# A change to a kernel

A Trainium2 kernel in Tile for eight cores. Each change is traced through the code before it is run; then its result is given, and at the end why.

## The inputs

From the reference program:

~~~python
kernel_name = 'mk_sandwich_d2_jaxref_r8_40702d'
~~~

The reference program's inputs, by name, type and shape, before any split over the cores:

~~~text
L0_attn_hidden_states: bfloat16 [2, 512, 256]
L0_attn_Wq: bfloat16 [256, 2048]
L0_attn_Wk: bfloat16 [256, 2048]
L0_attn_Wv: bfloat16 [256, 2048]
L0_attn_Wo: bfloat16 [2048, 256]
L0_attn_bo: bfloat16 [256]
L0_ffn_router_w: bfloat16 [256, 8]
L0_ffn_gate_w: bfloat16 [8, 256, 256]
L0_ffn_up_w: bfloat16 [8, 256, 256]
L0_ffn_down_w: bfloat16 [8, 256, 256]
L0_ffn_shared_gate_w: bfloat16 [256, 256]
L0_ffn_shared_up_w: bfloat16 [256, 256]
L0_ffn_shared_down_w: bfloat16 [256, 256]
L1_attn_Wqkv: bfloat16 [256, 384]
L1_attn_bqkv: bfloat16 [384]
L1_attn_Wo: bfloat16 [256, 256]
L1_attn_bo: bfloat16 [256]
L1_ffn_router_w: bfloat16 [256, 8]
L1_ffn_gate_w: bfloat16 [8, 256, 256]
L1_ffn_up_w: bfloat16 [8, 256, 256]
L1_ffn_down_w: bfloat16 [8, 256, 256]
L1_ffn_shared_gate_w: bfloat16 [256, 256]
L1_ffn_shared_up_w: bfloat16 [256, 256]
L1_ffn_shared_down_w: bfloat16 [256, 256]
~~~

## The kernel

This version passes the check below. Lines that stand in the diff are not repeated here, as marked.

~~~python
from concourse import mybir
import concourse.bass as bass
from contextlib import ExitStack
F32 = mybir.dt.float32
BF = mybir.dt.bfloat16
# ... lines 6 to 13 stand in the diff
        "L0_attn_hidden_states": ("core_a", None, None),
        "L0_attn_Wk": (None, hs),
# ... lines 16 to 33 stand in the diff
        SY.dma_start(out=xb[:, 0:2], in_=xr[:, 0:2])
        wkv = ct("wkv", [128, 2, 1024], BF)
# ... lines 36 to 51 stand in the diff
            SY.dma_start(out=rw[:], in_=ins[L + "_ffn_router_w"].rearrange("(k p) n -> p k n", p=128))
            w["r"] = rw
            gu = ct(L + "gu", [128, 9, 2, 2, 256], BF)
            dn = ct(L + "dn", [128, 9, 2, 256], BF)
            SY.dma_start(out=gu[:, 8, 0], in_=ins[L + "_ffn_shared_gate_w"].rearrange("(k p) n -> p k n", p=128))
            SY.dma_start(out=gu[:, 8, 1], in_=ins[L + "_ffn_shared_up_w"].rearrange("(k p) n -> p k n", p=128))
            SY.dma_start(out=dn[:, 8], in_=ins[L + "_ffn_shared_down_w"].rearrange("(k p) n -> p k n", p=128))
            for e in range(8):
                for q, nm in ((0, "gate"), (1, "up")):
                    SY.dma_start(out=gu[:, e, q], in_=ins[L + "_ffn_%s_w" % nm][e].rearrange("(k p) n -> p k n", p=128))
                if e % 2:
                    SY.dma_start(out=dn[:, e - 1:e + 1].rearrange("p e k n -> p (e k) n"),
# ... lines 64 to 101 stand in the diff
            mv = ct(nm + "mv", [128, 2], F32)
            V.bn_aggr(out=mv[:], in_=stt[:, i])
            rs = ct(nm + "rs", [128, 1], F32)
# ... lines 105 to 111 stand in the diff
                T.transpose(out=pv[:, i * 128:(i + 1) * 128], in_=s_, identity=(idn or ident)[:])
            if eng is S:
# ... lines 114 to 279 stand in the diff
            def act(e, pg):
# ... lines 281 to 453 stand in the diff
            cc.wait_inc(cc.sems[0], inc, acquire=[fall[:]])
        ov = outs[0][:].rearrange("b (t p) d -> p (b t) d", p=128)
        SY.dma_start(out=ov[:, 0:4], in_=fall[:, 0:4])
        S.dma_start(out=ov[:, 4:8], in_=fall[:, 4:8])
~~~

## The check

Each version is built for the chip and then run in the instruction-level simulator with its race detector on. The run must end, and the outputs must be finite and agree with the reference within bounds. A version can fail by a data race, a semaphore race, a deadlock, NaN or inf, wrong values, a read of memory that it has not written, or a refusal by the build. The simulator fills memory that was never written with NaN and refuses most reads of bytes that still belong to an earlier tile. Tile gives a tile its slot at its first write; tiles of one tag take their slots in the order in which the code first writes them, while other ready work may be reordered; a deadlock over slots is found when the kernel is built.

## Change 1, to the kernel above

~~~diff
--- before.py
+++ after.py
@@ -6,8 +6,10 @@
 FH = mybir.dt.float16
 ALU = mybir.AluOpType
 ACT = mybir.ActivationFunctionType
+ET = mybir.EngineType
 G = [list(range(8))]
 EPS = 1e-5
+KVS = 1.0 / 16.0
 def input_shard_spec():
     hs = ("core_b", "hbm")
     return {
@@ -16,18 +18,21 @@
         "L0_attn_Wv": (None, hs),
     }
 def kernel(tc, ins, outs):
+    with tc.manual_schedule(engines={ET.PE, ET.Activation, ET.DVE, ET.Pool}):
+        body(tc, ins, outs)
+def body(tc, ins, outs):
     nc = tc.nc
     V, S, T, P, SY = nc.vector, nc.scalar, nc.tensor, nc.gpsimd, nc.sync
     with ExitStack() as ctx:
         cst = ctx.enter_context(tc.sbuf_pool(name="cst", bufs=1))
         hp_ = ctx.enter_context(tc.sbuf_pool(name="hp", bufs=3))
-        ps = ctx.enter_context(tc.psum_pool(name="ps", bufs=3))
         def ct(name, shape, dt=FH):
             return cst.tile(shape, dt, name=name)
-        def bank(name="pa"):
-            return ps.tile([128, 1024], F32, name=name, tag="pa")
-        def small(name="pb"):
-            return ps.tile([128, 512], F32, name=name, tag="pb", bufs=2)
+        pool = {}
+        def pt_(name="pa"):
+            return pool["p"].tile([128, 512], F32, name=name, tag="r", bufs=pool["n"])
+        def keep(name):
+            return pool["p"].tile([128, 512], F32, name=name, tag="k" + name, bufs=1)
         x = ins["L0_attn_hidden_states"]
         xb = ct("xb", [128, 4, 256], BF)
         xr = x[0].rearrange("(t p) d -> p t d", p=128)
@@ -36,16 +41,12 @@
         S.dma_start(out=xb[:, 2:4], in_=xr[:, 2:4])
         SY.dma_start(out=wkv[:, :, 0:512], in_=ins["L0_attn_Wk"].rearrange("(k p) n -> p k n", p=128))
         S.dma_start(out=wkv[:, :, 512:1024], in_=ins["L0_attn_Wv"].rearrange("(k p) n -> p k n", p=128))
-        pid_s = SY.partition_id()
         pid_v = V.partition_id()
-        xo = ct("xo", [128, 256], BF)
-        SY.dma_start(out=xo[:], in_=x[0, bass.ds((pid_s % 4) * 128, 128), :])
         wq = ct("wq", [128, 2, 2048], BF)
         SY.dma_start(out=wq[:], in_=ins["L0_attn_Wq"].rearrange("(k p) n -> p k n", p=128))
         wo = ct("wo", [128, 16, 256], BF)
         SY.dma_start(out=wo[:], in_=ins["L0_attn_Wo"].rearrange("(k p) n -> p k n", p=128))
-        bo0 = ct("bo0", [1, 256], BF)
-        SY.dma_start(out=bo0[:], in_=ins["L0_attn_bo"].rearrange("(o n) -> o n", o=1))
+        brow = ct("brow", [128, 896], BF)
         def load_ffn(L):
             w = {}
             rw = ct(L + "rwb", [128, 2, 8], BF)
@@ -64,38 +65,40 @@
                                  in_=ins[L + "_ffn_down_w"][e - 1:e + 1].rearrange("e (k p) n -> p (e k) n", p=128))
             w["gu"], w["dn"] = gu, dn
             return w
-        W0 = load_ffn("L0")
-        wqkv = ct("wqkv", [128, 2, 384], BF)
-        SY.dma_start(out=wqkv[:], in_=ins["L1_attn_Wqkv"].rearrange("(k p) n -> p k n", p=128))
-        brow = ct("brow", [1, 384], BF)
-        SY.dma_start(out=brow[:], in_=ins["L1_attn_bqkv"].rearrange("(o n) -> o n", o=1))
-        bo1 = ct("bo1", [1, 256], BF)
-        SY.dma_start(out=bo1[:], in_=ins["L1_attn_bo"].rearrange("(o n) -> o n", o=1))
-        wop = ct("wop", [128, 4, 256], BF)
-        W1 = None
         zer = ct("zer", [128, 512], BF)
         V.memset(zer[:], 0.0)
-        mhalf = ct("mhalf", [128, 8], F32)
-        V.memset(mhalf[:], -0.5)
-        onesr = ct("onesr", [1, 128], BF)
-        V.memset(onesr[:], 1.0)
-        stt = ct("stt", [128, 12, 2, 6], F32)
-        V.memset(stt[:, :, 1, :], 0.0)
-        V.memset(stt[:, :, 1, 2:3], 256 * EPS)
         identf = ct("identf", [128, 128], F32)
         P.memset(identf[:], 0.0)
         P.affine_select(out=identf[:], in_=identf[:], compare_op=ALU.not_equal, fill=1.0, base=0,
                         pattern=[[-1, 128]], channel_multiplier=1)
+        junk = ct("junk", [128, 8], F32)
+        S.activation(out=junk[:], in_=zer[:, 0:8], func=ACT.Silu)
+        mhalf = ct("mhalf", [128, 8], F32)
+        V.memset(mhalf[:], -0.5)
+        phalf = ct("phalf", [128, 1], F32)
+        V.memset(phalf[:], 0.5)
+        stt = ct("stt", [128, 13, 2, 6], F32)
+        V.memset(stt[:, :, 1, :], 0.0)
+        V.memset(stt[:, :, 1, 2:3], 256 * EPS)
+        va = ct("va", [128, 4, 4, 2, 65])
+        V.memset(va[:, :, :, :, 64:65], 1.0)
         ident = ct("ident", [128, 128])
         V.tensor_copy(ident[:], identf[:])
+        hident = ct("hident", [128, 128])
+        P.memset(brow[:], 0.0)
+        iota8 = ct("iota8", [128, 8], F32)
+        P.iota(iota8[:], pattern=[[1, 8]], base=0, channel_multiplier=0, allow_small_or_imprecise_dtypes=True)
+        stA = ExitStack()
+        pool["p"] = stA.enter_context(tc.psum_pool(name="psA", bufs=1))
+        pool["n"] = 6
         def warm(n, dep=None, cols=512):
-            pt = bank("warm")
+            w = pool["p"].tile([128, 512], F32, name="warm", tag="w", bufs=1)
             for i in range(n):
-                T.matmul(out=pt[0:128 if dep is None else dep.shape[1], 0:cols], lhsT=zer[:, 0:128] if dep is None else dep,
+                T.matmul(out=w[0:128 if dep is None else dep.shape[1], 0:cols], lhsT=zer[:, 0:128] if dep is None else dep,
                          rhs=zer[:, 0:cols], start=True, stop=True)
-        warm(12)
+        warm(11)
         si = [0]
-        def ln_stats(src, nm):
+        def ln_stats(src, nm, pw=True):
             i = si[0]
             si[0] += 1
             V.bn_stats(out=stt[:, i, 0, :], in_=src)
@@ -105,7 +108,7 @@
             P.tensor_tensor(out=rs[:], in0=mv[:, 1:2], in1=mhalf[:, 0:1], op=ALU.pow)
             return mv, rs
         def transp(dst, src_tiles, eng, nm, dt=FH, idn=None):
-            pt = small("pt" + nm)
+            pt = pt_("pt" + nm)
             pv = pt[:].bitcast(dt) if dt != F32 else pt[:]
             n = len(src_tiles)
             for i, s_ in enumerate(src_tiles):
@@ -114,166 +117,229 @@
                 S.copy(out=dst, in_=pv[:, 0:n * 128])
             else:
                 V.tensor_copy(dst, pv[:, 0:n * 128])
-        mvA = ct("mvA", [128, 5, 2], F32)
-        rsA = ct("rsA", [128, 5], F32)
-        xn = ct("xn", [128, 5, 256])
-        xT = ct("xT", [128, 5, 2, 128])
-        def stats_a(t):
-            src = xb[:, t] if t < 4 else xo[:]
-            V.bn_stats(out=stt[:, si[0], 0, :], in_=src)
+        own = pid_v % 4
+        b4 = (pid_v // 4) * 4
+        mvA = ct("mvA", [128, 4, 2], F32)
+        rsA = ct("rsA", [128, 4], F32)
+        xn = ct("xn", [128, 4, 256])
+        xT = ct("xT", [128, 4, 2, 128])
+        for t in range(4):
+            V.bn_stats(out=stt[:, si[0], 0, :], in_=xb[:, t])
             V.bn_aggr(out=mvA[:, t], in_=stt[:, si[0]])
             si[0] += 1
-            V.tensor_scalar(out=xn[:, t], in0=src, scalar1=mvA[:, t, 0:1], scalar2=None, op0=ALU.subtract)
-        for t in range(4):
-            stats_a(t)
+            V.tensor_scalar(out=xn[:, t], in0=xb[:, t], scalar1=mvA[:, t, 0:1], scalar2=None, op0=ALU.subtract)
             if t % 2:
                 P.tensor_tensor(out=rsA[:, t - 1:t + 1], in0=mvA[:, t - 1:t + 1, 1], in1=mhalf[:, 0:2], op=ALU.pow)
-            transp(xT[:, t].rearrange("p k n -> p (k n)"), [xn[:, t, 0:128], xn[:, t, 128:256]],
-                   S if t % 2 else V, "A%d" % t)
         ka = ct("ka", [128, 4, 512])
-        va = ct("va", [128, 4, 4, 2, 65])
-        V.memset(va[:, :, :, :, 64:65], 1.0)
-        pkk = ps.tile([128, 1024], F32, name="pkk", tag="pa")
+        pkk = [keep("pkk0"), keep("pkk1")]
+        pool["n"] = 5
+        def trA(t):
+            transp(xT[:, t].rearrange("p k n -> p (k n)"), [xn[:, t, 0:128], xn[:, t, 128:256]], S, "A%d" % t)
+        def kvproj(t):
+            pk, pv = pt_("pk"), pt_("pv")
+            for c, p in enumerate((pk, pv)):
+                for dk in range(2):
+                    T.matmul(out=p[:], lhsT=xT[:, t, dk], rhs=wkv[:, dk, c * 512:(c + 1) * 512], start=dk == 0, stop=dk == 1)
+            S.activation(out=ka[:, t], in_=pk[:], func=ACT.Relu, scale=rsA[:, t:t + 1])
+            V.tensor_scalar(out=va[:, t, :, :, 0:64], in0=pv[:].rearrange("p (h a w) -> p h a w", a=2, w=64),
+                            scalar1=rsA[:, t:t + 1], scalar2=None, op0=ALU.mult)
         def kvmm(t):
             for h in range(4):
-                o0 = (h // 2) * 512 + (h % 2) * 130
-                T.matmul(out=pkk[:, o0:o0 + 130], lhsT=ka[:, t, h * 128:(h + 1) * 128],
+                T.matmul(out=pkk[h // 2][:, (h % 2) * 130:(h % 2) * 130 + 130], lhsT=ka[:, t, h * 128:(h + 1) * 128],
                          rhs=va[:, t, h].rearrange("p a w -> p (a w)"),
                          start=(t == 0 and h % 2 == 0), stop=t == 3, skip_group_check=True)
-        for t in range(4):
-            pk = bank("pkv")
-            for c in range(2):
-                for dk in range(2):
-                    T.matmul(out=pk[:, c * 512:(c + 1) * 512], lhsT=xT[:, t, dk], rhs=wkv[:, dk, c * 512:(c + 1) * 512],
-                             start=dk == 0, stop=dk == 1)
-            S.activation(out=ka[:, t], in_=pk[:, 0:512], func=ACT.Relu, scale=rsA[:, t:t + 1])
-            V.tensor_scalar(out=va[:, t, :, :, 0:64], in0=pk[:, 512:1024].rearrange("p (h a w) -> p h a w", a=2, w=64),
-                            scalar1=rsA[:, t:t + 1], scalar2=None, op0=ALU.mult)
-            if t:
-                kvmm(t - 1)
+        trA(0)
+        trA(1)
+        warm(2)
+        trA(2)
+        kvproj(0)
+        trA(3)
+        kvproj(1)
+        kvmm(0)
+        kvproj(2)
+        kvmm(1)
+        kvproj(3)
+        kvmm(2)
+        xTo = ct("xTo", [128, 256])
+        V.tensor_copy(xTo[:], xT[:, bass.ds(own, 1)].rearrange("p s k n -> p (s k n)"))
         kvmm(3)
-        pay = ct("pay", [128, 4, 65], BF)
-        kvall = ct("kvall", [128, 8, 260], BF)
-        for hh in range(2):
-            for b in range(2):
-                src = pkk[64 * hh:64 * hh + 64, b * 512:b * 512 + 260].rearrange("p (h w) -> p h w", w=130)[:, :, 65 * hh:65 * hh + 65]
+        pay = ct("pay", [128, 4, 65])
+        kvall = ct("kvall", [128, 8, 260])
+        for b in range(2):
+            for hh in range(2):
+                src = pkk[b][64 * hh:64 * hh + 64, 0:260].rearrange("p (h w) -> p h w", w=130)[:, :, 65 * hh:65 * hh + 65]
+                dst = pay[64 * hh:64 * hh + 64, 2 * b:2 * b + 2]
                 if b == 0:
-                    V.tensor_copy(pay[64 * hh:64 * hh + 64, 2 * b:2 * b + 2], src)
+                    V.tensor_scalar(out=dst, in0=src, scalar1=KVS, scalar2=None, op0=ALU.mult)
                 else:
-                    S.copy(out=pay[64 * hh:64 * hh + 64, 2 * b:2 * b + 2], in_=src)
+                    S.mul(out=dst, in_=src, mul=KVS)
         with tc.collective(replica_groups=G, shared_outs=[kvall[:]], sems=1) as cc:
             inc = cc.remote_dma_broadcast_einops(kvall[:], pay[:].rearrange("p h w -> p (h w)"),
                                                  remote_sem=cc.sems[0], repeat="R p f -> S p R f")
             cc.wait_inc(cc.sems[0], inc, acquire=[kvall[:]])
-        stats_a(4)
-        P.tensor_tensor(out=rsA[:, 4:5], in0=mvA[:, 4:5, 1], in1=mhalf[:, 0:1], op=ALU.pow)
-        V.tensor_scalar(out=xn[:, 4], in0=xn[:, 4], scalar1=rsA[:, 4:5], scalar2=None, op0=ALU.mult)
-        transp(xT[:, 4].rearrange("p k n -> p (k n)"), [xn[:, 4, 0:128], xn[:, 4, 128:256]], S, "A4")
         qT = ct("qT", [128, 16, 128])
-        for hq in range(2):
-            pq = bank("pq")
-            for i in range(8):
-                c = hq * 8 + i
+        for i in range(4):
+            pq = pt_("pq")
+            for k in range(4):
+                c = i * 4 + k
                 for dk in range(2):
-                    T.matmul(out=pq[:, i * 128:(i + 1) * 128], lhsT=wq[:, dk, c * 128:(c + 1) * 128], rhs=xT[:, 4, dk],
-                             start=dk == 0, stop=dk == 1)
-            for i in range(2):
-                dst = qT[:, hq * 8 + 4 * i:hq * 8 + 4 * i + 4].rearrange("p a b -> p (a b)")
-                if i:
-                    V.tensor_scalar(out=dst, in0=pq[:, 512:1024], scalar1=0.0, scalar2=None, op0=ALU.max)
-                else:
-                    S.activation(out=dst, in_=pq[:, 0:512], func=ACT.Relu)
-        kvb = ct("kvb", [128, 16, 128], BF)
-        ksb = ct("ksb", [128, 16, 2], BF)
-        P.memset(kvb[:], 0.0)
-        P.memset(ksb[:], 0.0)
-        b4 = (pid_v // 4) * 4
-        warm(8, qT[:, 15])
+                    T.matmul(out=pq[:, k * 128:(k + 1) * 128], lhsT=wq[:, dk, c * 128:(c + 1) * 128],
+                             rhs=xTo[:, dk * 128:dk * 128 + 128], start=dk == 0, stop=dk == 1)
+            dst = qT[:, 4 * i:4 * i + 4].rearrange("p a b -> p (a b)")
+            if i % 2:
+                V.tensor_scalar(out=dst, in0=pq[:], scalar1=0.0, scalar2=None, op0=ALU.max)
+            else:
+                S.activation(out=dst, in_=pq[:], func=ACT.Relu)
+        xo = ct("xo", [128, 256], BF)
+        V.tensor_copy(xo[:], xb[:, bass.ds(own, 1)].rearrange("p s n -> p (s n)"))
+        clipA = ct("clipA", [128, 1], F32)
+        V.tensor_copy(clipA[:], mvA[:, bass.ds(own, 1), 1:2].rearrange("p s n -> p (s n)"))
+        P.tensor_tensor(out=clipA[:], in0=clipA[:], in1=phalf[:], op=ALU.pow)
+        P.tensor_scalar(out=clipA[:], in0=clipA[:], scalar1=1e-6 * KVS, scalar2=None, op0=ALU.mult)
+        V.tensor_scalar(out=hident[:], in0=identf[:], scalar1=0.5, scalar2=None, op0=ALU.mult)
+        SY.dma_start(out=brow[0:1, 0:256], in_=ins["L0_attn_bo"].rearrange("(o n) -> o n", o=1))
+        SY.dma_start(out=brow[0:1, 256:640], in_=ins["L1_attn_bqkv"].rearrange("(o n) -> o n", o=1))
+        SY.dma_start(out=brow[0:1, 640:896], in_=ins["L1_attn_bo"].rearrange("(o n) -> o n", o=1))
+        W0 = load_ffn("L0")
+        wqkv = ct("wqkv", [128, 2, 384], BF)
+        SY.dma_start(out=wqkv[:], in_=ins["L1_attn_Wqkv"].rearrange("(k p) n -> p k n", p=128))
+        wo1 = ct("wo1", [128, 2, 256], BF)
+        SY.dma_start(out=wo1[:], in_=ins["L1_attn_Wo"].rearrange("(k p) n -> p k n", p=128))
+        W1 = load_ffn("L1")
+        e0 = ct("e0", [128, 128], BF)
+        P.memset(e0[:], 0.0)
+        P.memset(e0[0:1], 1.0)
+        wqp = ct("wqp", [128, 2, 2, 4, 128], BF)
+        wkp = ct("wkp", [128, 2, 2, 128], BF)
+        bqp = ct("bqp", [128, 2, 4, 128], BF)
+        bkp = ct("bkp", [128, 2, 128], BF)
+        for t_ in (wqp, wkp, bqp, bkp):
+            P.memset(t_[:], 0.0)
+        onesm = ct("onesm", [128, 128], F32)
+        V.memset(onesm[:], 1.0 / 256)
+        rwf = {}
+        def prep_router(L, W):
+            r0 = ct(L + "rw0", [128, 2, 8], F32)
+            V.tensor_copy(r0[:], W["r"][:])
+            pr = pt_("pr")
+            for dk in range(2):
+                T.matmul(out=pr[:, 0:8], lhsT=onesm[:], rhs=r0[:, dk], start=dk == 0, stop=dk == 1)
+            rwf[L] = ct(L + "rwf", [128, 2, 8], F32)
+            for dk in range(2):
+                V.tensor_tensor(out=rwf[L][:, dk], in0=r0[:, dk], in1=pr[:, 0:8], op=ALU.subtract)
+        prep_router("L0", W0)
+        prep_router("L1", W1)
+        warm(6)
+        kvs = ct("kvs", [128, 16, 65])
+        V.tensor_copy(kvs[:].rearrange("p h w -> p (h w)"), kvall[:, bass.ds(b4, 4)].rearrange("p s f -> p (s f)"))
+        for dk in range(2):
+            for v in range(2):
+                P.tensor_copy(wqp[:, dk, v].rearrange("p r (j d) -> p r j d", d=32)[:, :, :, 0:8],
+                              wqkv[:, dk, 0:256].rearrange("p (j v r d) -> p v r j d", v=2, r=4, d=8)[:, v])
+                P.tensor_copy(wkp[:, dk, v].rearrange("p (j d) -> p j d", d=32)[:, :, 0:8],
+                              wqkv[:, dk, 256:320].rearrange("p (j v d) -> p v j d", v=2, d=8)[:, v])
+        for v in range(2):
+            P.tensor_copy(bqp[0:1, v].rearrange("p r (j d) -> p r j d", d=32)[:, :, :, 0:8],
+                          brow[0:1, 256:512].rearrange("p (j v r d) -> p v r j d", v=2, r=4, d=8)[:, v])
+            P.tensor_copy(bkp[0:1, v].rearrange("p (j d) -> p j d", d=32)[:, :, 0:8],
+                          brow[0:1, 512:576].rearrange("p (j v d) -> p v j d", v=2, d=8)[:, v])
+        pn = [pt_("pn0"), pt_("pn1")]
+        for c in range(16):
+            for hh in range(2):
+                sl = slice(64 * hh, 64 * hh + 64)
+                T.matmul(out=pn[hh][:, c:c + 1], lhsT=qT[sl, c], rhs=kvs[sl, c, 64:65], start=True, stop=True)
+        nrm = ct("nrm", [128, 2, 16], F32)
         for hh in range(2):
-            sl = slice(64 * hh, 64 * hh + 64)
-            src = kvall[sl, bass.ds(b4, 4)].rearrange("p s (h w) -> p (s h) w", w=65)
-            V.tensor_copy(ksb[sl, :, hh:hh + 1], src[:, :, 64:65])
-        for hh in range(2):
-            sl = slice(64 * hh, 64 * hh + 64)
-            src = kvall[sl, bass.ds(b4, 4)].rearrange("p s (h w) -> p (s h) w", w=65)
-            V.tensor_copy(kvb[sl, :, 64 * hh:64 * hh + 64], src[:, :, 0:64])
-        pn = small("pn")
-        for c in range(16):
-            T.matmul(out=pn[:, 2 * c:2 * c + 2], lhsT=qT[:, c], rhs=ksb[:, c], start=True, stop=True)
-        nrm = ct("nrm", [128, 32], F32)
-        V.tensor_scalar(out=nrm[:], in0=pn[:, 0:32], scalar1=1e-6, scalar2=None, op0=ALU.max)
+            V.tensor_scalar(out=nrm[:, hh], in0=pn[hh][:, 0:16], scalar1=clipA[:], scalar2=None, op0=ALU.max)
         V.reciprocal(nrm[:], nrm[:])
-        on = ct("on", [128, 16, 128])
+        on = ct("on", [128, 16, 2, 64])
         oT = ct("oT", [128, 16, 128])
+        pool["n"] = 5
+        pos = {}
         for q2 in range(2):
-            po = bank("po")
+            pos[q2] = [pt_("po"), pt_("po")]
             for i in range(8):
                 c = q2 * 8 + i
-                T.matmul(out=po[:, i * 128:(i + 1) * 128], lhsT=qT[:, c], rhs=kvb[:, c], start=True, stop=True)
-            for i in range(2):
-                c0 = q2 * 8 + i * 4
-                if q2 == 1 and i == 1:
-                    for h in range(8):
-                        S.activation(out=on[:, c0:c0 + 4].rearrange("p a (b w) -> p (a b) w", w=64)[:, h],
-                                     in_=po[:, i * 512 + h * 64:i * 512 + h * 64 + 64], func=ACT.Copy,
-                                     scale=nrm[:, 2 * c0 + h:2 * c0 + h + 1])
+                for hh in range(2):
+                    sl = slice(64 * hh, 64 * hh + 64)
+                    T.matmul(out=pos[q2][hh][:, i * 64:(i + 1) * 64], lhsT=qT[sl, c], rhs=kvs[sl, c, 0:64], start=True, stop=True)
+            for hh in range(2):
+                V.tensor_tensor(out=on[:, q2 * 8:q2 * 8 + 8, hh],
+                                in0=pos[q2][hh][:].rearrange("p (h w) -> p h w", w=64),
+                                in1=nrm[:, hh, q2 * 8:q2 * 8 + 8].unsqueeze(2).to_broadcast([128, 8, 64]), op=ALU.mult)
+        pw = keep("pkk0")
+        T.matmul(out=pw[:, 0:256], lhsT=e0[:], rhs=brow[:, 0:256], start=True, stop=False)
+        warm(2)
+        for c8 in range(2):
+            pts = []
+            for h_ in range(2):
+                pt = pt_("ptO")
+                pv = pt[:, 0:256].bitcast(FH)
+                for i in range(4):
+                    T.transpose(out=pv[:, i * 128:(i + 1) * 128], in_=on[:, c8 * 8 + h_ * 4 + i].rearrange("p a b -> p (a b)"), identity=ident[:])
+                dst = oT[:, c8 * 8 + h_ * 4:c8 * 8 + h_ * 4 + 4].rearrange("p a b -> p (a b)")
+                if c8 == 1 and h_ == 1:
+                    V.tensor_copy(dst, pv)
                 else:
-                    V.tensor_tensor(out=on[:, c0:c0 + 4].rearrange("p a (b w) -> p (a b) w", w=64),
-                                    in0=po[:, i * 512:(i + 1) * 512].rearrange("p (h w) -> p h w", w=64),
-                                    in1=nrm[:, 2 * c0:2 * c0 + 8].unsqueeze(2).to_broadcast([128, 8, 64]), op=ALU.mult)
-        pw = small("pwA")
-        T.matmul(out=pw[:, 0:256], lhsT=onesr[:], rhs=bo0[:], start=True, stop=False)
-        for c4 in range(4):
-            pt = bank("ptO")
-            pv = pt[:, 0:256].bitcast(FH)
-            for i in range(4):
-                T.transpose(out=pv[:, i * 128:(i + 1) * 128], in_=on[:, c4 * 4 + i], identity=ident[:])
-            dst = oT[:, c4 * 4:c4 * 4 + 4].rearrange("p a b -> p (a b)")
-            S.copy(out=dst, in_=pv)
-        for c in range(16):
-            T.matmul(out=pw[:, 0:256], lhsT=oT[:, c], rhs=wo[:, c], start=False, stop=c == 15)
+                    S.copy(out=dst, in_=pv)
+            for c in range(c8 * 8, c8 * 8 + 8):
+                T.matmul(out=pw[:, 0:256], lhsT=oT[:, c], rhs=wo[:, c], start=False, stop=c == 15)
         def residual(pw_ap, xprev, nm):
             mv, rs = ln_stats(pw_ap, nm)
             xa = ct(nm + "xa", [128, 256], F32)
             V.scalar_tensor_tensor(out=xa[:], in0=pw_ap, scalar=rs[:], in1=xprev, op0=ALU.mult, op1=ALU.add)
-            nm_ = ct(nm + "nm", [128, 1], F32)
-            P.tensor_tensor(out=nm_[:], in0=mv[:, 0:1], in1=rs[:], op=ALU.mult)
             xnew = ct(nm + "x", [128, 256], F32)
-            P.tensor_scalar(out=xnew[:], in0=xa[:], scalar1=nm_[:], scalar2=None, op0=ALU.subtract)
-            return xa, xnew, mv
-        x1a, x1, mvr = residual(pw[:, 0:256], xo[:], "r0")
-        iota8 = ct("iota8", [128, 8], F32)
-        P.iota(iota8[:], pattern=[[1, 8]], base=0, channel_multiplier=0, allow_small_or_imprecise_dtypes=True)
-        esel = ct("esel", [8, 8, 128])
-        P.memset(esel[:], 0.5)
-        P.affine_select(out=esel[:], in_=esel[:], compare_op=ALU.is_equal, fill=0.0, base=0,
-                        pattern=[[-1, 8], [0, 128]], channel_multiplier=1)
-        rwf = {}
-        for L, W in (("L0", W0),):
-            rwf[L] = ct(L + "rwf", [128, 2, 8], F32)
-            P.tensor_copy(rwf[L][:], W["r"][:])
-        def moe(xin, xres, W, L, last=False):
+            def exact():
+                nm_ = ct(nm + "nm", [128, 1], F32)
+                P.tensor_tensor(out=nm_[:], in0=mv[:, 0:1], in1=rs[:], op=ALU.mult)
+                P.tensor_scalar(out=xnew[:], in0=xa[:], scalar1=nm_[:], scalar2=None, op0=ALU.subtract)
+            return xa, xnew, exact
+        def moe(xin, exact, W, L, last=False):
+            py = keep("py" + L)
+            xTf = ct(L + "xTf", [128, 2, 128], F32)
+            transp(xTf[:].rearrange("p k n -> p (k n)"), [xin[:, 0:128], xin[:, 128:256]], S, L + "f", F32, identf)
+            pl = pt_("pl")
+            for dk in range(2):
+                T.matmul(out=pl[:, 0:8], lhsT=xTf[:, dk], rhs=rwf[L][:, dk], start=dk == 0, stop=dk == 1)
             mv, rs = ln_stats(xin[:], L + "m")
-            xnf = ct(L + "xnf", [128, 256], F32)
-            V.tensor_scalar(out=xnf[:], in0=xin[:], scalar1=mv[:, 0:1], scalar2=rs[:], op0=ALU.subtract, op1=ALU.mult)
-            xTf = ct(L + "xTf", [128, 2, 128], F32)
-            transp(xTf[:].rearrange("p k n -> p (k n)"), [xnf[:, 0:128], xnf[:, 128:256]], V, L + "f", F32, identf)
+            exact()
+            xnh = ct(L + "xnh", [128, 256])
+            V.tensor_scalar(out=xnh[:], in0=xin[:], scalar1=mv[:, 0:1], scalar2=None, op0=ALU.subtract)
+            m8 = ct(L + "m8", [128, 8], F32)
+            V.max(out=m8[:], in_=pl[:, 0:8])
+            th = ct(L + "th", [128, 1], F32)
+            hrs = ct(L + "hrs", [128, 1], F32)
+            V.tensor_scalar(out=hrs[:], in0=rs[:], scalar1=0.5, scalar2=None, op0=ALU.mult)
+            S.activation(out=th[:], in_=m8[:, 0:1], func=ACT.Tanh, scale=hrs[:])
+            dr = ct(L + "dr", [128, 128])
+            V.tensor_scalar(out=dr[:], in0=ident[:], scalar1=rs[:], scalar2=None, op0=ALU.mult)
+            pxb = pt_("pxb")
+            for dk in range(2):
+                T.matmul(out=pxb[:, dk * 128:dk * 128 + 128], lhsT=xnh[:, dk * 128:dk * 128 + 128], rhs=dr[:], start=True, stop=True)
             xTb = ct(L + "xTb", [128, 2, 128])
-            S.copy(out=xTb[:], in_=xTf[:])
-            xnh = ct(L + "xnh", [128, 256])
-            P.tensor_copy(xnh[:], xnf[:])
-            pl = small("pl")
-            for dk in range(2):
-                T.matmul(out=pl[:, 0:8], lhsT=xTf[:, dk], rhs=rwf[L][:, dk], start=dk == 0, stop=dk == 1)
-            py = small("py" + L)
+            S.copy(out=xTb[:].rearrange("p k n -> p (k n)"), in_=pxb[:, 0:256])
+            dsc = ct(L + "dsc", [128, 128])
+            V.scalar_tensor_tensor(out=dsc[:], in0=dr[:], scalar=th[:], in1=dr[:], op0=ALU.mult, op1=ALU.add)
+            pxs = pt_("pxs")
+            for dk in range(2):
+                T.matmul(out=pxs[:, dk * 128:dk * 128 + 128], lhsT=xnh[:, dk * 128:dk * 128 + 128], rhs=dsc[:], start=True, stop=True)
+            xsT = ct(L + "xsT", [128, 2, 128])
+            ix = ct(L + "ix", [128, 8], mybir.dt.uint32)
+            V.max_index(out=ix[:], in_max=m8[:], in_values=pl[:, 0:8])
+            V.tensor_copy(xsT[:].rearrange("p k n -> p (k n)"), pxs[:, 0:256])
+            ixf = ct(L + "ixf", [128, 1], F32)
+            V.tensor_copy(ixf[:], ix[:, 0:1])
+            mask = ct(L + "mask", [128, 8])
+            V.tensor_scalar(out=mask[:], in0=iota8[:], scalar1=ixf[:], scalar2=None, op0=ALU.is_equal)
+            M = ct(L + "M", [128, 8, 128])
             first = [True]
             def gu(e):
                 xt = xTb if e == 8 else xsT
-                pg = bank("pg")
+                pg = pt_("pg")
                 for q in range(2):
                     for f in range(2):
                         for dk in range(2):
-                            T.matmul(out=pg[:, q * 512 + f * 128:q * 512 + f * 128 + 128],
+                            T.matmul(out=pg[:, q * 256 + f * 128:q * 256 + f * 128 + 128],
                                      lhsT=W["gu"][:, e, q, dk, f * 128:f * 128 + 128],
                                      rhs=xt[:, dk], start=dk == 0, stop=dk == 1)
                 return pg
@@ -281,173 +347,146 @@
                 sg = hp_.tile([128, 256], FH, name="sg", tag="sg")
                 S.activation(out=sg[:], in_=pg[:, 0:256], func=ACT.Silu, scale=1.0 if e == 8 else 0.5)
                 h = hp_.tile([128, 2, 128], FH, name="h", tag="h")
-                V.tensor_tensor(out=h[:].rearrange("p f t -> p (f t)"), in0=pg[:, 512:768], in1=sg[:], op=ALU.mult)
+                V.tensor_tensor(out=h[:].rearrange("p f t -> p (f t)"), in0=pg[:, 256:512], in1=sg[:], op=ALU.mult)
                 if e < 8:
                     hm = hp_.tile([128, 2, 128], FH, name="hm", tag="hm")
                     V.tensor_tensor(out=hm[:], in0=h[:], in1=M[:, e].unsqueeze(1).to_broadcast([128, 2, 128]), op=ALU.mult)
-                    return hm
-                return h
+                    return hm, sg
+                return h, sg
             def down(e, hm):
                 for f in range(2):
                     T.matmul(out=py[:, 0:256], lhsT=hm[:, f], rhs=W["dn"][:, e, f], start=first[0], stop=(e == 7 and f == 1))
                     first[0] = False
             pg8 = gu(8)
-            m8 = ct(L + "m8", [128, 8], F32)
-            lg = ct(L + "lg", [128, 8], F32)
-            V.tensor_copy(lg[:], pl[:, 0:8])
-            V.max(out=m8[:], in_=lg[:])
-            th = ct(L + "th", [128, 1], F32)
-            S.activation(out=th[:], in_=m8[:, 0:1], func=ACT.Tanh, scale=0.5)
-            ix = ct(L + "ix", [128, 8], mybir.dt.uint32)
-            V.max_index(out=ix[:], in_max=m8[:], in_values=lg[:])
-            ixf = ct(L + "ixf", [128, 1], F32)
-            V.tensor_copy(ixf[:], ix[:, 0:1])
-            dsc = ct(L + "dsc", [128, 128])
-            V.scalar_tensor_tensor(out=dsc[:], in0=identf[:], scalar=th[:], in1=identf[:], op0=ALU.mult, op1=ALU.add)
-            mask = ct(L + "mask", [128, 8])
-            V.tensor_scalar(out=mask[:], in0=iota8[:], scalar1=ixf[:], scalar2=None, op0=ALU.is_equal)
-            xsT = ct(L + "xsT", [128, 2, 128])
-            pxs = small("pxs")
-            for dk in range(2):
-                T.matmul(out=pxs[:, dk * 128:dk * 128 + 128], lhsT=xnh[:, dk * 128:dk * 128 + 128], rhs=dsc[:], start=True, stop=True)
-            V.tensor_copy(xsT[:].rearrange("p k n -> p (k n)"), pxs[:, 0:256])
-            hm8 = act(8, pg8)
-            pmt = small("pmt")
-            pmv = pmt[:].bitcast(FH)
-            T.transpose(out=pmv[0:8, 0:128], in_=mask[:], identity=ident[:])
-            mT = ct(L + "mT", [8, 128])
-            V.tensor_copy(mT[:], pmv[0:8, 0:128])
-            M = ct(L + "M", [128, 8, 128])
-            pm = bank("pm")
+            pgs = gu(0)
             for i in range(2):
+                pm = pt_("pm")
                 for e in range(4):
-                    T.matmul(out=pm[:, i * 512 + e * 128:i * 512 + e * 128 + 128], lhsT=esel[:, i * 4 + e], rhs=mT[:], start=True, stop=True)
-                S.copy(out=M[:, i * 4:i * 4 + 4].rearrange("p e t -> p (e t)"), in_=pm[:, i * 512:i * 512 + 512])
-            pgs = gu(0)
+                    T.matmul(out=pm[:, e * 128:e * 128 + 128], lhsT=mask[:, i * 4 + e:i * 4 + e + 1].to_broadcast([128, 128]),
+                             rhs=hident[:], start=True, stop=True)
+                if i == 0:
+                    hm8, _ = act(8, pg8)
+                S.copy(out=M[:, i * 4:i * 4 + 4].rearrange("p e t -> p (e t)"), in_=pm[:])
+            pg1 = gu(1)
             down(8, hm8)
+            nxt = pg1
             for e in range(8):
-                nxt = gu(e + 1) if e < 7 else None
-                hm = act(e, pgs)
+                hm, sg = act(e, pgs)
+                pgs = nxt
+                nxt = gu(e + 2) if e < 6 else None
                 down(e, hm)
-                pgs = nxt
             if not last:
-                warm(8, hm[:, 0])
+                S.activation(out=junk[:], in_=sg[:, 0:8], func=ACT.Exp)
+                warm(10, hm[:, 0])
             return py[:, 0:256]
-        pyo = moe(x1a, x1, W0, "L0")
-        x2a, x2, _ = residual(pyo, x1[:], "r1")
-        wqp = ct("wqp", [128, 2, 2, 4, 128], BF)
-        wkp = ct("wkp", [128, 2, 2, 128], BF)
-        bqp = ct("bqp", [1, 2, 4, 128], BF)
-        bkp = ct("bkp", [1, 2, 128], BF)
-        for t_ in (wqp, wkp, bqp, bkp, wop):
-            P.memset(t_[:], 0.0)
-        for j in range(4):
-            for v in range(2):
-                r0 = (2 * j + v) * 32
-                SY.dma_start(out=wop[32 * j + 8 * v:32 * j + 8 * v + 8],
-                             in_=ins["L1_attn_Wo"][r0:r0 + 32, :].rearrange("(r d) n -> d r n", d=8))
-        W1 = load_ffn("L1")
-        rwf["L1"] = ct("L1rwf", [128, 2, 8], F32)
-        P.tensor_copy(rwf["L1"][:], W1["r"][:])
-        for v in range(2):
-            for dk in range(2):
-                P.tensor_copy(wqp[:, dk, v].rearrange("p r (j d) -> p r j d", d=32)[:, :, :, 0:8],
-                              wqkv[:, dk, 0:256].rearrange("p (j v r d) -> p v r j d", v=2, r=4, d=8)[:, v])
-                P.tensor_copy(wkp[:, dk, v].rearrange("p (j d) -> p j d", d=32)[:, :, 0:8],
-                              wqkv[:, dk, 256:320].rearrange("p (j v d) -> p v j d", v=2, d=8)[:, v])
-            P.tensor_copy(bqp[:, v].rearrange("p r (j d) -> p r j d", d=32)[:, :, :, 0:8],
-                          brow[:, 0:256].rearrange("p (j v r d) -> p v r j d", v=2, r=4, d=8)[:, v])
-            P.tensor_copy(bkp[:, v].rearrange("p (j d) -> p j d", d=32)[:, :, 0:8],
-                          brow[:, 256:320].rearrange("p (j v d) -> p v j d", v=2, d=8)[:, v])
-        vpad = ct("vpad", [128, 4, 4, 2, 32])
-        P.memset(vpad[:], 0.0)
-        opad = ct("opad", [128, 2, 32], BF)
-        P.memset(opad[:], 1.0)
-        P.memset(opad[:, 0, 8:16], 0.0)
-        P.memset(opad[:, 1, 0:8], 0.0)
+        x1a, x1, ex1 = residual(pw[:, 0:256], xo[:], "r0")
+        warm(5)
+        pyo = moe(x1a, ex1, W0, "L0")
+        x2a, x2, ex2 = residual(pyo, x1[:], "r1")
         mv, rs = ln_stats(x2a[:], "c")
+        ex2()
         xc = ct("xc", [128, 256])
         V.tensor_scalar(out=xc[:], in0=x2a[:], scalar1=mv[:, 0:1], scalar2=rs[:], op0=ALU.subtract, op1=ALU.mult)
         xcT = ct("xcT", [128, 2, 128])
         transp(xcT[:].rearrange("p k n -> p (k n)"), [xc[:, 0:128], xc[:, 128:256]], V, "c")
         kvp = ct("kvp", [128, 320])
-        pkc = bank("pkc")
         for v in range(2):
-            for dk in range(2):
-                T.matmul(out=pkc[:, v * 128:v * 128 + 128], lhsT=wkp[:, dk, v], rhs=xcT[:, dk], start=dk == 0, stop=False)
-            T.matmul(out=pkc[:, v * 128:v * 128 + 128], lhsT=bkp[:, v], rhs=onesr[:], start=False, stop=True)
+            pkc = pt_("pkc")
+            for dk in range(2):
+                T.matmul(out=pkc[:, 0:128], lhsT=wkp[:, dk, v], rhs=xcT[:, dk], start=dk == 0, stop=False)
+            T.matmul(out=pkc[:, 0:128], lhsT=bkp[:, v], rhs=e0[:], start=False, stop=True)
+            if v:
+                V.tensor_copy(kvp[:, v * 128:v * 128 + 128], pkc[:, 0:128])
+            else:
+                S.copy(out=kvp[:, v * 128:v * 128 + 128], in_=pkc[:, 0:128])
+        pvc = pt_("pvc")
         for dk in range(2):
-            T.matmul(out=pkc[:, 512:576], lhsT=xcT[:, dk], rhs=wqkv[:, dk, 320:384], start=dk == 0, stop=False)
-        T.matmul(out=pkc[:, 512:576], lhsT=onesr[:], rhs=brow[:, 320:384], start=False, stop=True)
-        V.tensor_copy(kvp[:, 0:256], pkc[:, 0:256])
-        S.copy(out=kvp[:, 256:320], in_=pkc[:, 512:576])
+            T.matmul(out=pvc[:, 0:64], lhsT=xcT[:, dk], rhs=wqkv[:, dk, 320:384], start=dk == 0, stop=False)
+        T.matmul(out=pvc[:, 0:64], lhsT=e0[:], rhs=brow[:, 576:640], start=False, stop=True)
+        V.tensor_copy(kvp[:, 256:320], pvc[:, 0:64])
         kva = ct("kva", [128, 8, 320])
         with tc.collective(replica_groups=G, shared_outs=[kva[:]], sems=1) as cc:
             inc = cc.remote_dma_broadcast_einops(kva[:], kvp[:], remote_sem=cc.sems[0], repeat="R p f -> S p R f")
             cc.wait_inc(cc.sems[0], inc, acquire=[kva[:]])
         qc = ct("qc", [128, 2, 4, 128])
         for v in range(2):
-            pqc = small("pqc")
+            pqc = pt_("pqc")
             for r in range(4):
                 o = pqc[:, r * 128:r * 128 + 128]
                 for dk in range(2):
                     T.matmul(out=o, lhsT=wqp[:, dk, v, r], rhs=xcT[:, dk], start=dk == 0, stop=False)
-                T.matmul(out=o, lhsT=bqp[:, v, r], rhs=onesr[:], start=False, stop=True)
+                T.matmul(out=o, lhsT=bqp[:, v, r], rhs=e0[:], start=False, stop=True)
             if v:
                 V.tensor_copy(qc[:, v].rearrange("p r t -> p (r t)"), pqc[:])
             else:
                 S.copy(out=qc[:, v].rearrange("p r t -> p (r t)"), in_=pqc[:])
+        stA.close()
+        stC = ExitStack()
+        psC = stC.enter_context(tc.psum_pool(name="psC", bufs=1))
+        pool["p"] = psC
         kc = ct("kc", [128, 4, 2, 128])
-        own = pid_v % 4
-        def put_v(kt, src):
-            for v in range(2):
-                V.tensor_copy(vpad[:, kt, :, v, 8 * v:8 * v + 8], src.rearrange("p (j v d) -> p v j d", v=2, d=8)[:, v])
-        put_v(0, kvp[:, 256:320])
+        v9 = ct("v9", [128, 4, 8, 9])
+        V.memset(v9[:, :, :, 8:9], 1.0)
+        V.tensor_copy(v9[:, 0, :, 0:8], kvp[:, 256:320].rearrange("p (g d) -> p g d", d=8))
         for i in range(1, 4):
             sl = bass.ds(b4 + (own + i) % 4, 1)
             V.tensor_copy(kc[:, i].rearrange("p v t -> p (v t)"), kva[:, sl, 0:256].rearrange("p s f -> p (s f)"))
-            put_v(i, kva[:, sl, 256:320].rearrange("p s f -> p (s f)"))
-        num = small("num")
-        den = small("den")
+            V.tensor_copy(v9[:, i, :, 0:8], kva[:, sl, 256:320].rearrange("p s (g d) -> p (s g) d", d=8))
+        av = psC.tile([128, 512], F32, name="av", tag="av", bufs=1)
         SCL = 1.0 / (8.0 ** 0.5)
         units = [(kt, v, jp) for kt in range(4) for v in range(2) for jp in range(2)]
         def scores(u):
             kt, v, jp = units[u]
-            psc = bank("psc")
+            psc = psC.tile([128, 1024], F32, name="psc", tag="psc", bufs=3)
             for i in range(2):
                 j = jp * 2 + i
                 kk = kvp[32 * j:32 * j + 8, v * 128:v * 128 + 128] if kt == 0 else kc[32 * j:32 * j + 8, kt, v]
                 T.matmul(out=psc[:, i * 512:i * 512 + 512], lhsT=kk,
                          rhs=qc[32 * j:32 * j + 8, v].rearrange("p r t -> p (r t)"), start=True, stop=True)
             return psc
+        def av_mm(u, pe):
+            kt, v, jp = units[u]
+            for i in range(2):
+                g = (jp * 2 + i) * 2 + v
+                for r in range(4):
+                    h = 4 * g + r
+                    T.matmul(out=av[:, h * 9:h * 9 + 9], lhsT=pe[:, i, r * 128:r * 128 + 128], rhs=v9[:, kt, g],
+                             start=(u == 0 and i == 0 and r == 0), stop=kt == 3, skip_group_check=True)
         pend = [scores(0), scores(1), scores(2)]
-        for u, (kt, v, jp) in enumerate(units):
+        prev = None
+        for u in range(16):
             psc = pend.pop(0)
             pe = hp_.tile([128, 2, 512], BF, name="pe", tag="pe")
             S.activation(out=pe[:].rearrange("p a b -> p (a b)"), in_=psc[:], func=ACT.Exp, scale=SCL)
             if u + 3 < 16:
                 pend.append(scores(u + 3))
-            st_, sp_ = (kt == 0 and v == 0), (kt == 3 and v == 1)
-            for i in range(2):
-                j = jp * 2 + i
-                T.matmul(out=num[32 * j:32 * j + 32, :], lhsT=vpad[:, kt, j, v], rhs=pe[:, i], start=st_, stop=sp_)
-                T.matmul(out=den[32 * j:32 * j + 32, :], lhsT=opad[:, v], rhs=pe[:, i], start=st_, stop=sp_)
-        rd = ct("rd", [128, 512], F32)
-        V.reciprocal(rd[:], den[:])
-        oc = ct("oc", [128, 4, 128])
-        V.tensor_tensor(out=oc[:].rearrange("p r t -> p (r t)"), in0=num[:], in1=rd[:], op=ALU.mult)
-        pw2 = small("pwC")
-        T.matmul(out=pw2[:, 0:256], lhsT=onesr[:], rhs=bo1[:], start=True, stop=False)
-        for r in range(4):
-            T.matmul(out=pw2[:, 0:256], lhsT=oc[:, r], rhs=wop[:, r], start=False, stop=r == 3)
-        warm(8, oc[:, 3])
-        x3a, x3, _ = residual(pw2[:, 0:256], x2[:], "r2")
-        pyo = moe(x3a, x3, W1, "L1", last=True)
+            if u >= 13:
+                warm(2)
+            av_mm(u, pe)
+        S.activation(out=junk[:], in_=pe[:, 0, 0:8], func=ACT.Silu)
+        stC.close()
+        stD = ctx.enter_context(ExitStack())
+        rd = ct("rd", [128, 32], F32)
+        a3 = av[:, 0:288].rearrange("p (h w) -> p h w", w=9)
+        V.reciprocal(rd[:], a3[:, :, 8])
+        oc = ct("oc", [128, 32, 8])
+        V.tensor_tensor(out=oc[:], in0=a3[:, :, 0:8], in1=rd[:].unsqueeze(2).to_broadcast([128, 32, 8]), op=ALU.mult)
+        pool["p"] = stD.enter_context(tc.psum_pool(name="psD", bufs=1))
+        ocT = ct("ocT", [128, 2, 128])
+        ocf = oc[:].rearrange("p h d -> p (h d)")
+        pw2 = keep("pw2")
+        T.matmul(out=pw2[:, 0:256], lhsT=e0[:], rhs=brow[:, 640:896], start=True, stop=False)
+        transp(ocT[:].rearrange("p k n -> p (k n)"), [ocf[:, 0:128], ocf[:, 128:256]], V, "oc")
+        for k in range(2):
+            T.matmul(out=pw2[:, 0:256], lhsT=ocT[:, k], rhs=wo1[:, k], start=False, stop=k == 1)
+        x3a, x3, ex3 = residual(pw2[:, 0:256], x2[:], "r2")
+        warm(6)
+        pyo = moe(x3a, ex3, W1, "L1", last=True)
         mv, rs = ln_stats(pyo, "fin")
         y = ct("finy", [128, 256], F32)
-        V.tensor_scalar(out=y[:], in0=pyo, scalar1=mv[:, 0:1], scalar2=rs[:], op0=ALU.subtract, op1=ALU.mult)
+        V.tensor_scalar(out=y[:], in0=pyo, scalar1=mv[:, 0:1], scalar2=None, op0=ALU.subtract)
         fin = ct("fin", [128, 256], BF)
-        V.tensor_tensor(out=fin[:], in0=y[:], in1=x3[:], op=ALU.add)
+        V.scalar_tensor_tensor(out=fin[:], in0=y[:], scalar=rs[:], in1=x3[:], op0=ALU.mult, op1=ALU.add)
         fall = ct("fall", [128, 8, 256], BF)
         with tc.collective(replica_groups=G, shared_outs=[fall[:]], sems=1) as cc:
             inc = cc.remote_dma_broadcast_einops(fall[:], fin[:], remote_sem=cc.sems[0], repeat="R p f -> S p R f")
~~~

### Trace

1. The hunks, in the diff's order.
 - Header: adds `ET`, `KVS`. `kernel` runs `body` under `tc.manual_schedule` for PE, Activation, DVE and Pool.
 - Pools: the single PSUM pool `ps` (tag "pa" [128,1024] bufs=3, tag "pb" [128,512] bufs=2) goes. `pt_` uses tag "r" with `bufs=pool["n"]`; `keep(name)` uses tag "k"+name, bufs=1.
 - Loads: `xo` and biases move; `brow` becomes [128,896].
 - Constants: `phalf`, `va`, `hident`, `iota8`, `junk`; pool `psA`, with `warm` on tag "w".
 - Phase A: `trA`, `kvproj`, `kvmm`, with `pkk` as two kept banks; payload scaled by `KVS`, in fp16.
 - Query and attention: `qT`, `clipA`, `kvs`, `pn`, `pos`, `on`, `oT`, `pw`.
 - MoE: router on raw x, diagonal scaling, `M` by a broadcast `mask`, `py = keep("py" + L)`.
 - Layer 1: `psC` with `av`, `psc`; then `psD` with `pw2` and the second MoE.
 - Final: `rs` is applied in the last combined op.

2. Fixed operands of the early phase. `S.activation(out=junk[:], in_=zer[:, 0:8], ...)` reads `zer`, written by `V.memset(zer[:], 0.0)`. `P.memset(brow[:], 0.0)` covers rows 1 to 127 before the three DMAs into row 0. `e0` is zero except row 0, so `lhsT=e0[:], rhs=brow[:, 0:256]` adds row 0 to each token. Could NaN enter through the other 127 rows? Both operands have zeros there. Closed.

3. Phase A. `kvproj(t)` writes `pk` and `pv`, one 512-column bank each. `kvmm` writes `pkk[h // 2]` at 0:130 and 130:260. Does the second group lose the first's bits? `start=(t == 0 and h % 2 == 0)` is true at h=0 for bank 0 and h=2 for bank 1 only. The Trainium skill's PSUM page says that a first_mm clears the whole bank's bits, while a later matmul without it overwrites where the bit is clear. At t=0, h=1 and h=3 overwrite; t=1 to 3 add. Sound.

4. Normalisation. `xTo` is centred but not multiplied by 1/std, so q is std times too large. Relu is homogeneous, and `nrm` carries the same factor. `clipA` is `(var + EPS)^0.5 * 1e-6 * KVS`, which scales the floor by both std and the payload factor. Numerator and denominator both hold `KVS`. The quotient is the earlier one.

5. MoE values. `onesm` is 1/256, so `pr` is each router column's mean and `rwf` is centred: raw x times `rwf` gives centred logits without the row scale. Argmax is unaffected because rs is positive. `th` is tanh(0.5·rs·logit). `dsc` is `dr*th + dr`, so `xsT` is the normalised x times (1+tanh), twice the sigmoid-gated input. `Silu` takes scale 0.5, and `rhs=hident[:]` makes `M` 0.5 times the mask. The factors agree. `V.max` and `V.max_index` have one PSUM input each, which VectorE allows.

6. PSUM space in `psA`, counted by tag. A [128,512] F32 tile is 512·4 = 2048 bytes per partition, one bank.
 - "w": `tag="w", bufs=1`, 1 bank.
 - "kpkk0" and "kpkk1": `pkk = [keep("pkk0"), keep("pkk1")]`, 2 banks.
 - "r": which n is in force at the first `pt_`? `pool["n"] = 6` stands before `warm(11)`, but `warm` does not use `pt_`. The loop over t has no `transp`. `pool["n"] = 5` precedes the first `trA(0)`, so 5 banks.
 Subtotal 1 + 2 + 5 = 8 banks, 16,384 bytes, all of PSUM.

7. Does anything add a tag to `psA` afterwards? `pw = keep("pkk0")` reuses "kpkk0", no growth. The MoE runs `py = keep("py" + L)`; with L="L0" the name is "pyL0" and the tag "kpyL0", a new one. `moe(x1a, ex1, W0, "L0")` is called before `stA.close()`, so `pool["p"]` is still `psA`. The total becomes 9 banks, 18,432 bytes against 16,384.

8. Can the ninth bank come from a tag that has fallen idle? "kpkk1" is last read by the `pay` copies and never named again, so a bank is free in time. But slots are shared by tag: `bufs` slots belong to one tag, and "kpyL0" differs from "kpkk1". Does n shrink to make room? The only later setting is `pool["n"] = 5` before `pos`, the same number. So "r" stays at 5. Only lifetime-based reuse across tags inside one pool would make this fit, and no line requests that.

9. A check of this counting on other pools. The earlier kernel had 3·2 + 2·1 = 8 banks. `psC`: `av` 1, `psc` 3·2 = 6, "w" 1, total 8. `psD`: "r" 5, "kpw2" 1, "kpyL1" 1, "w" 1, total 8. Each of those lands exactly on 8 when every tag owns its slots. Only `psA` does not.

10. Slot rotation for "r" at 5, in case space were granted. In `moe`: transposed tile, `pl`, `pxb`, `pxs`, `pg8` fill five slots; `gu(0)` takes the transposed tile's slot after `xTf` is copied; the two `pm` take those of `pl` and `pxb`; `gu(1)` takes that of `pxs`. At e=0, `act(0, ...)` precedes `gu(2)`, which can take `pg8`'s slot, read by `act(8, pg8)` earlier. The middle trip e=3 asks for `gu(5)` after `act(3)`. At e=6 nothing is requested. No cycle.

11. The end of `psC`. `stC.close()` stands before `V.reciprocal(rd[:], a3[:, :, 8])` and the `oc` product, both of which read `av`, a `psC` tile. Could another tile take the bank first? `psD` is entered after both lines, so program order puts the reads before any `psD` write, but the access comes after the pool's exit. Whether the builder admits it or drops the protecting dependency is not settled by a printed line. This stays a possible second fault.

12. Attention in layer 1. `av` columns run to h=31: 31·9+9 = 288, within 512. The single `start` at u=0, i=0, r=0 clears the bank's bits; the other heads first overwrite, then add over kt=0 to 3. `v9[:, :, :, 8:9]` is 1, so column 8 is the denominator. `pe` has bufs=3 and is freed by `av_mm` each trip. Closed.

13. SBUF: both layers' expert weights were already resident; `vpad`, `wop`, `kvb` and others are gone. The skipped total is not close to a printed limit.

14. Weighing. The arithmetic and the slot order hold. The first fault in time is at the build: `psA` needs 9 banks once `keep("pyL0")` is made, where 8 exist. It does not depend on the schedule, only on tags owning their slots, which the other pools' exact totals support. The read of `av` after `stC.close()` ranks second. The forecast is a refusal for PSUM space.

Verdict before the run: the build refuses it (chance of passing: 23 in 100).

### Result

The version was refused by the build.

~~~text
ValueError: Not enough space for pool "psA" with 18 kb per partition, max_allocated=0 in MemoryType.PSUM. There was 8 banks left
Pool allocated at kernel.py:112
~~~

## Trying a fix

Steps 6 to 8 found it: the message's "psA" at 18 kb is nine 2 KiB banks against "8 banks left". They are "w" 1, "kpkk0" and "kpkk1" 2, "r" 5, and "kpyL0" 1. The accumulator must reuse "kpkk1", idle after the `pay` copies; step 11's early close is mended too.

~~~diff
--- before.py
+++ after.py
@@ -296,5 +296,5 @@
             return xa, xnew, exact
         def moe(xin, exact, W, L, last=False):
-            py = keep("py" + L)
+            py = keep("pkk1")
             xTf = ct(L + "xTf", [128, 2, 128], F32)
             transp(xTf[:].rearrange("p k n -> p (k n)"), [xin[:, 0:128], xin[:, 128:256]], S, L + "f", F32, identf)
@@ -465,5 +465,4 @@
             av_mm(u, pe)
         S.activation(out=junk[:], in_=pe[:, 0, 0:8], func=ACT.Silu)
-        stC.close()
         stD = ctx.enter_context(ExitStack())
         rd = ct("rd", [128, 32], F32)
@@ -472,4 +471,5 @@
         oc = ct("oc", [128, 32, 8])
         V.tensor_tensor(out=oc[:], in0=a3[:, :, 0:8], in1=rd[:].unsqueeze(2).to_broadcast([128, 32, 8]), op=ALU.mult)
+        stC.close()
         pool["p"] = stD.enter_context(tc.psum_pool(name="psD", bufs=1))
         ocT = ct("ocT", [128, 2, 128])
~~~

`psA` falls to 1 + 2 + 5 = 8 banks. In `psD` the new tag replaces "kpyL1", so its total stays at 8. The first write of `py` waits only for the `pay` copies, issued long before. Closing `psC` after the `oc` product keeps `av` inside its pool. The remaining risk is a fault that the refusal hid, in values, broadcast operands or the manual order. Chance of passing: 77 in 100.

The patched version passed the check.

The run confirms that the patched version builds and passes; it was not run on a chip. Giving `py` the idle tag cures the fault for the check and gives up only its own tag. The moved `stC.close()` was not tested alone, so "mended" calls a doubt of step 11 a fault. "waits only for the `pay` copies" holds for L0; in `psD` that tag is new. `keep("pkk0")` would also fit, untested.

## Why change 1 failed

Without `offset=`, slots are shared only within a tag, so a pool reserves the sum over its tags; the code and the refused total agree on that. Before the change the accumulator needed no space of its own: `py = small("py" + L)` varied only the tile's name, and `small` put every such tile in the tag "pb" with `bufs=2`. In `keep` the name is part of the tag.

On a chip. The build refuses this version, so no program exists and nothing reaches a chip.

The trace in hindsight. The forecast of a refusal was right. Steps 6 to 8 decided it, and they hold.

In step 10, `prep_router` and the attention also draw on tag "r" before the MoE, but here `gu(0)` still takes the slot of the fifth "r" tile before it. That is the transposed tile, because `pl`, `pxb`, `pxs` and `pg8` lie between.

Step 11's doubt, the read of `av` after `stC.close()`, is not decided by the printed runs: the refusal names `psA` alone, and the patched version moves the close behind the reads.

To carry over. When PSUM tags in a pool without `offset=` are renamed or split, add up bufs times the banks of the largest tile over every tag used in that pool, even where an earlier pool had a tag of the same name, and including tags built from a function's argument, and compare with the banks that other open pools leave, here all eight; without `offset=` an idle slot of one tag does not make room for another.
